# A change to a kernel

A Trainium2 kernel in Tile for eight cores. Each change is traced through the code before it is run; then its result is given, and at the end why.

## The inputs

From the reference program:

~~~python
kernel_name = 'mk_macaron_d1_jaxref_r8_1e8380'
~~~

The reference program's inputs, by name, type and shape, before any split over the cores:

~~~text
L0_attn_x: bfloat16 [32, 256, 128]
L0_attn_in_w1: bfloat16 [512, 128]
L0_attn_conv_w1: bfloat16 [256, 1, 4]
L0_attn_conv_b1: bfloat16 [256]
L0_attn_xp_w1: bfloat16 [40, 256]
L0_attn_dtp_w1: bfloat16 [256, 8]
L0_attn_dtp_b1: bfloat16 [256]
L0_attn_A_log1: bfloat16 [256, 16]
L0_attn_Dvec1: bfloat16 [256]
L0_attn_out_w1: bfloat16 [128, 256]
L0_attn_in_w2: bfloat16 [512, 128]
L0_attn_conv_w2: bfloat16 [256, 1, 4]
L0_attn_conv_b2: bfloat16 [256]
L0_attn_xp_w2: bfloat16 [40, 256]
L0_attn_dtp_w2: bfloat16 [256, 8]
L0_attn_dtp_b2: bfloat16 [256]
L0_attn_A_log2: bfloat16 [256, 16]
L0_attn_Dvec2: bfloat16 [256]
L0_attn_out_w2: bfloat16 [128, 256]
L0_ffn_gate_w: bfloat16 [8, 128]
L0_ffn_wg: bfloat16 [8, 512, 128]
L0_ffn_wu: bfloat16 [8, 512, 128]
L0_ffn_wd: bfloat16 [8, 128, 512]
~~~

## The kernel

This version passes the check below.

~~~python
import numpy as np
from concourse import mybir
import concourse.bass as bass
AF = mybir.ActivationFunctionType
ALU = mybir.AluOpType
AX = mybir.AxisListType
BF = mybir.dt.bfloat16
F32 = mybir.dt.float32
NB, L, H = 4, 256, 128
E, I = 8, 512
DI, NS, K = 256, 16, 4
P = 128
def input_shard_spec():
    return {"L0_attn_x": (("core_a", "core_b", "hbm"), None, None)}
def kernel(tc, ins, outs):
    nc = tc.nc
    V, S, G, T = nc.vector, nc.scalar, nc.gpsimd, nc.tensor
    x_in = ins["L0_attn_x"]
    out = outs[0]
    ident_d = nc.inline_tensor(np.eye(P, dtype=np.float32), name="ident_c")
    anti_d = nc.inline_tensor(np.ascontiguousarray(np.eye(P, dtype=np.float32)[::-1]), name="anti_c")
    from contextlib import ExitStack
    es = ExitStack()
    cp = es.enter_context(tc.sbuf_pool(name="const", bufs=1))
    wp = es.enter_context(tc.sbuf_pool(name="work", bufs=2))
    pp = es.enter_context(tc.psum_pool(name="ps", bufs=2))
    dp = es.enter_context(tc.tile_pool(name="dram", bufs=2, space=bass.MemoryType.DRAM))
    ph = {}
    def psum(shape, dt=F32):
        return pp.tile(shape, dt, name="mm", tag="mm")
    identf = cp.tile([P, P], F32, name="identf")
    antif = cp.tile([P, P], F32, name="antif")
    ident = cp.tile([P, P], BF, name="ident")
    anti = cp.tile([P, P], BF, name="anti")
    nc.sync.dma_start(out=identf[:], in_=ident_d[:, :])
    nc.scalar.dma_start(out=antif[:], in_=anti_d[:, :])
    V.tensor_copy(ident[:], identf[:])
    V.tensor_copy(anti[:], antif[:])
    ebase = cp.tile([P, 4, 8], F32, name="ebase")
    V.memset(ebase[:], float(np.e))
    ones1 = cp.tile([P, 1], F32, name="ones1")
    V.memset(ones1[:], 1.0)
    mhalf = cp.tile([P, 2], F32, name="mhalf")
    V.memset(mhalf[:], -0.5)
    x_sb = []
    for b in range(NB):
        xb = cp.tile([P, 2, H], BF, name=f"xb{b}")
        xf = cp.tile([P, 2, H], F32, name=f"xf{b}")
        nc.sync.dma_start(out=xb[:], in_=x_in[b].rearrange("(p k) h -> p k h", k=2))
        V.tensor_copy(xf[:], xb[:])
        x_sb.append(xf)
    gate_n = cp.tile([E, H], BF, name="gate_n")
    nc.sync.dma_start(out=gate_n[:], in_=ins["L0_ffn_gate_w"][:, :])
    gateT = cp.tile([H, E], BF, name="gateT")
    tp = psum([P, 1024], BF)
    T.transpose(tp[:, :E], gate_n[:], ident[:E, :E])
    V.tensor_copy(gateT[:], tp[:, :E])
    wgT = cp.tile([H, E, I], BF, name="wgT")
    wuT = cp.tile([H, E, I], BF, name="wuT")
    wdT = cp.tile([P, E, 4, H], BF, name="wdT")
    def load_expert(e):
        wgn = ph['w'].tile([P, 4, H], BF, name="wgn", bufs=3)
        wun = ph['w'].tile([P, 4, H], BF, name="wun", bufs=3)
        wdn = ph['w'].tile([H, I], BF, name="wdn", bufs=3)
        nc.sync.dma_start(out=wgn[:], in_=ins["L0_ffn_wg"][e].rearrange("(p c) h -> p c h", c=4))
        nc.scalar.dma_start(out=wun[:], in_=ins["L0_ffn_wu"][e].rearrange("(p c) h -> p c h", c=4))
        nc.sync.dma_start(out=wdn[:], in_=ins["L0_ffn_wd"][e])
        t1 = psum([P, 1024], BF)
        for c in range(4):
            T.transpose(t1[:, c * P:(c + 1) * P], wgn[:, c], ident[:])
        for c in range(4):
            T.transpose(t1[:, 512 + c * P:512 + (c + 1) * P], wun[:, c], ident[:])
        V.tensor_copy(wgT[:, e], t1[:, :512])
        S.copy(wuT[:, e], t1[:, 512:])
        t2 = psum([P, 1024], BF)
        wv = wdn[:].rearrange("h (p c) -> h c p", c=4)
        for c in range(4):
            T.transpose(t2[:, c * P:(c + 1) * P], wv[:, c], ident[:])
        V.tensor_copy(wdT[:, e], t2[:, :512].rearrange("p (c h) -> p c h", c=4))
    M = []
    def load_mamba(s):
        m = {}
        inw = ph['w'].tile([P, 4, H], BF, name="inw")
        nc.sync.dma_start(out=inw[:], in_=ins["L0_attn_in_w" + s].rearrange("(c p) h -> p c h", p=P))
        small = ph['w'].tile([P, 2, 31], BF, name="small")
        for (nm, lo, w) in (("conv_w", 0, 4), ("conv_b", 4, 1), ("dtp_w", 5, 8), ("dtp_b", 13, 1),
                            ("A_log", 14, 16), ("Dvec", 30, 1)):
            a = ins["L0_attn_" + nm + s]
            src = a.rearrange("(c p) -> p c", p=P).unsqueeze(2) if len(a.shape) == 1 else (
                a.rearrange("(c p) o k -> p c (o k)", p=P) if len(a.shape) == 3 else a.rearrange("(c p) k -> p c k", p=P))
            nc.scalar.dma_start(out=small[:, :, lo:lo + w], in_=src, allow_slow_non_contiguous=True)
        smf = cp.tile([P, 2, 31], F32, name="smf" + s)
        V.tensor_copy(smf[:], small[:])
        m["sm"] = smf
        A = cp.tile([P, 2, NS], F32, name="A" + s)
        S.activation(A[:], smf[:, :, 14:30], AF.Exp)
        V.tensor_scalar(A[:], A[:], -1.0, None, ALU.mult)
        m["A"] = A
        xpn = ph['w'].tile([40, DI], BF, name="xpn")
        nc.sync.dma_start(out=xpn[:], in_=ins["L0_attn_xp_w" + s][:, :])
        ouw = ph['w'].tile([P, DI], BF, name="ouw")
        nc.sync.dma_start(out=ouw[:], in_=ins["L0_attn_out_w" + s][:, :])
        cw = ph['w'].tile([P, 2, 4, H], BF, name="cw")
        for h in range(2):
            for k in range(4):
                V.tensor_scalar(cw[:, h, k], inw[:, h], smf[:, h, k:k + 1], None, ALU.mult)
        xiT = cp.tile([H, 2, 4, P], BF, name="xiT" + s)
        t1 = psum([P, 1024], BF)
        for h in range(2):
            for k in range(4):
                T.transpose(t1[:, (h * 4 + k) * P:(h * 4 + k + 1) * P], cw[:, h, k], ident[:])
        S.copy(xiT[:].rearrange("p a b c -> p (a b c)"), t1[:])
        zT = cp.tile([H, 2, P], BF, name="zT" + s)
        outT = cp.tile([P, 2, H], BF, name="outT" + s)
        xpT = cp.tile([P, 2, 40], BF, name="xpT" + s)
        dtT = ph['w'].tile([8, 2, P], BF, name="dtT")
        t2 = psum([P, 1024], BF)
        for h in range(2):
            T.transpose(t2[:, h * P:(h + 1) * P], inw[:, 2 + h], ident[:])
            T.transpose(t2[:, 256 + h * P:256 + (h + 1) * P], ouw[:, h * P:(h + 1) * P], ident[:])
            T.transpose(t2[:, 512 + h * 40:512 + (h + 1) * 40], xpn[:, h * P:(h + 1) * P], ident[:40, :40])
            T.transpose(t2[:8, 640 + h * P:640 + (h + 1) * P], small[:, h, 5:13], ident[:])
        V.tensor_copy(zT[:].rearrange("p a b -> p (a b)"), t2[:, :256])
        V.tensor_copy(outT[:].rearrange("p a b -> p (a b)"), t2[:, 256:512])
        V.tensor_copy(xpT[:].rearrange("p a b -> p (a b)"), t2[:, 512:592])
        V.tensor_copy(dtT[:].rearrange("p a b -> p (a b)"), t2[:8, 640:896])
        t3 = psum([P, 512])
        for h in range(2):
            T.matmul(t3[:, h * 256:(h + 1) * 256], xpn[:8, h * P:(h + 1) * P], dtT[:].rearrange("p a b -> p (a b)"),
                     start=True, stop=True)
        wdt = cp.tile([P, 2, DI], BF, name="wdt" + s)
        V.tensor_copy(wdt[:].rearrange("p a b -> p (a b)"), t3[:])
        dD = cp.tile([P, 2, P], BF, name="dD" + s)
        for h in range(2):
            V.tensor_scalar(dD[:, h], ident[:], smf[:, h, 30:31], None, ALU.mult)
        m.update(xiT=xiT, zT=zT, outT=outT, xpT=xpT, wdt=wdt, dD=dD)
        M.append(m)
    def layernorm(b):
        xf = x_sb[b]
        st = wp.tile([P, 2, 6], F32, name="st", bufs=4)
        mv = wp.tile([P, 2, 2], F32, name="mv", bufs=4)
        rs = wp.tile([P, 2], F32, name="rs", bufs=4)
        xn = wp.tile([P, 2, H], BF, name="xn", bufs=4)
        for k in range(2):
            V.bn_stats(st[:, k], xf[:, k])
            V.bn_aggr(mv[:, k], st[:, k])
        V.tensor_scalar(rs[:], mv[:, :, 1], 1e-5, None, ALU.add)
        G.tensor_tensor(rs[:], rs[:], mhalf[:], ALU.pow)
        for k in range(2):
            V.tensor_scalar(xn[:, k], xf[:, k], mv[:, k, 0:1], rs[:, k:k + 1], ALU.subtract, ALU.mult)
        return xn
    def route(p):
        xnT = wp.tile([H, 4, P], BF, name="xnT", bufs=2)
        tx = psum([P, 1024], BF)
        for i in range(2):
            xn = layernorm(2 * p + i)
            for k in range(2):
                T.transpose(tx[:, (2 * i + k) * P:(2 * i + k + 1) * P], xn[:, k], ident[:])
        S.copy(xnT[:].rearrange("p a b -> p (a b)"), tx[:, :512])
        lg_ps = psum([P, 512])
        for k in range(4):
            T.matmul(lg_ps[:, k * 8:(k + 1) * 8], xnT[:, k], gateT[:], start=True, stop=True)
        sh = [P, 4, 8]
        lg = wp.tile(sh, F32, name="lg")
        V.tensor_copy(lg[:].rearrange("p a b -> p (a b)"), lg_ps[:, :32])
        srt = wp.tile(sh, F32, name="srt")
        for k in range(4):
            V.max(srt[:, k], lg[:, k])
        d = wp.tile(sh, F32, name="d")
        V.tensor_tensor(d[:], lg[:], srt[:, :, 0:1].broadcast_to(sh), ALU.subtract)
        G.tensor_tensor(d[:], ebase[:], d[:], ALU.pow)
        msk = wp.tile(sh, F32, name="msk")
        V.tensor_tensor(msk[:], lg[:], srt[:, :, 1:2].broadcast_to(sh), ALU.is_ge)
        V.tensor_tensor(d[:], d[:], msk[:], ALU.mult)
        sm = wp.tile([P, 4], F32, name="sm")
        V.reduce_sum(sm[:], d[:], axis=AX.X)
        V.tensor_scalar(sm[:], sm[:], 2.0, None, ALU.mult)
        V.reciprocal(sm[:], sm[:])
        w = wp.tile(sh, BF, name="w")
        V.tensor_tensor(w[:], d[:], sm[:].unsqueeze(2).broadcast_to(sh), ALU.mult)
        wt_ps = psum([P, 1024], BF)
        for k in range(4):
            T.transpose(wt_ps[:8, k * P:(k + 1) * P], w[:, k], ident[:])
        wt = wp.tile([8, 512], BF, name="wt")
        V.tensor_copy(wt[:], wt_ps[:8, :512])
        wt_d = dp.tile([8, 512], BF, name="wt_d")
        nc.sync.dma_start(out=wt_d[:], in_=wt[:])
        wrep = ph['w'].tile([P, 8, 512], BF, name="wrep", bufs=1)
        nc.sync.dma_start(out=wrep[:], in_=wt_d[:].unsqueeze(0).broadcast_to([P, 8, 512]))
        xw = ph['w'].tile([H, 8, 512], BF, name="xw", bufs=2)
        xv = xnT[:].rearrange("p a b -> p (a b)")
        V.tensor_tensor(xw[:], wrep[:], xv.unsqueeze(1).broadcast_to([P, 8, 512]), ALU.mult)
        return xv, xw
    def moe(p, mp, rt):
        xv, xw = rt
        acc = mp.tile([P, 4, H], F32, name="acc", bufs=2)
        for e in range(E):
            for ic in range(4):
                g = mp.tile([P, 512], F32, name="g", bufs=2)
                u = mp.tile([P, 512], F32, name="u", bufs=2)
                T.matmul(g[:], wgT[:, e, ic * P:(ic + 1) * P], xv, start=True, stop=True)
                T.matmul(u[:], wuT[:, e, ic * P:(ic + 1) * P], xw[:, e], start=True, stop=True)
                sg = ph['w'].tile([P, 512], BF, name="sg", bufs=3)
                S.activation(sg[:], g[:], AF.Silu)
                hd = ph['w'].tile([P, 512], BF, name="hd", bufs=3)
                V.tensor_tensor(hd[:], sg[:], u[:], ALU.mult)
                for k in range(4):
                    T.matmul(acc[:, k], hd[:, k * P:(k + 1) * P], wdT[:, e, ic],
                             start=(e == 0 and ic == 0 and k == 0), stop=(e == E - 1 and ic == 3),
                             skip_group_check=True)
                yield
        for i in range(2):
            xb = x_sb[2 * p + i]
            V.tensor_tensor(xb[:], xb[:], acc[:, 2 * i:2 * i + 2], ALU.add)
        yield
    D = []
    for r in range(2):
        D.append(dict(
            xc=cp.tile([P, 2, 2, 512], BF, name=f"xc{r}"), sz=cp.tile([P, 2, 2, 512], BF, name=f"sz{r}"),
            dl=cp.tile([P, 2, 2, 512], F32, name=f"dl{r}"), ds=cp.tile([P, 2, 512], F32, name=f"ds{r}"),
            du=cp.tile([P, 2, 2, 512], BF, name=f"du{r}"), cbu=cp.tile([P, 2, 512], BF, name=f"cbu{r}"),
            bc=dp.tile([32, 2, 512], BF, name=f"bc{r}", bufs=1)))
    ones16 = cp.tile([16, P], BF, name="ones16")
    V.memset(ones16[:], 1.0)
    def pre(p):
        c0 = p * 256
        xns = [layernorm(2 * p + i) for i in range(2)]
        yield
        for r in range(2):
            m, d = M[r], D[r]
            sm = m["sm"]
            tx = psum([P, 2, 2, P])
            for i in range(2):
                for k in range(2):
                    T.matmul(tx[:, k, i], xns[i][:, k if r == 0 else 1 - k], ident[:] if r == 0 else anti[:],
                             start=True, stop=True)
            xT = wp.tile([H, 2, 2, 2 + P], BF, name="xT")
            G.memset(xT[:, :, :, 0:2], 0.0)
            S.copy(xT[:, :, :, 2:], tx[:])
            yield
            for h in range(2):
                xc_ps = psum([P, 2, 2, P])
                for q in range(2):
                    for tap in range(4):
                        o = q - 3 + tap
                        T.matmul(xc_ps[:, q], m["xiT"][:, h, tap], xT[:, o % 2, :, 2 + o // 2:2 + o // 2 + P],
                                 start=(tap == 0), stop=(tap == 3))
                S.activation(d["xc"][:, h, :, c0:c0 + 256], xc_ps[:].rearrange("p a b c -> p a (b c)"), AF.Silu,
                             bias=sm[:, h, 4:5])
                z_ps = psum([P, 2, 2, P])
                for q in range(2):
                    T.matmul(z_ps[:, q], m["zT"][:, h], xT[:, q, :, 2:], start=True, stop=True)
                S.activation(d["sz"][:, h, :, c0:c0 + 256], z_ps[:].rearrange("p a b c -> p a (b c)"), AF.Silu)
                yield
            xs = [d["xc"][:, kk, :, c0:c0 + 256] for kk in range(2)]
            bc_ps = psum([P, 2, 256])
            for kk in range(2):
                T.matmul(bc_ps[:32], m["xpT"][:, kk, 8:40], xs[kk], start=(kk == 0), stop=(kk == 1))
            bc = wp.tile([32, 2, 256], BF, name="bc")
            S.copy(bc[:], bc_ps[:32])
            nc.sync.dma_start(out=d["bc"][:, :, c0:c0 + 256], in_=bc[:])
            c_ps = psum([P, 512])
            for kk in range(2):
                T.matmul(c_ps[:16, :256], m["xpT"][:, kk, 24:40], d["xc"][:, kk, 0, c0:c0 + 256],
                         start=(kk == 0), stop=(kk == 1))
            cb = wp.tile([16, 256], BF, name="cb")
            V.tensor_tensor(cb[:], bc[:16, 0], c_ps[:16, :256], ALU.mult)
            yield
            cb_ps = psum([P, 512])
            T.matmul(cb_ps[:, :256], ones16[:], cb[:], start=True, stop=True)
            cbr = wp.tile([P, 256], BF, name="cbr", bufs=4)
            S.copy(cbr[:], cb_ps[:, :256])
            d[f"cbr{p}"] = cbr
            yield
    def gates(p, r):
        c0 = p * 256
        m, d = M[r], D[r]
        sm = m["sm"]
        for h in range(2):
            dl_ps = psum([P, 2, 256])
            for kk in range(2):
                T.matmul(dl_ps[:], m["wdt"][:, kk, h * P:(h + 1) * P], d["xc"][:, kk, :, c0:c0 + 256],
                         start=(kk == 0), stop=(kk == 1))
            lo = wp.tile([P, 2, 256], F32, name="lo")
            V.tensor_scalar(lo[:], dl_ps[:], sm[:, h, 13:14], 30.0, ALU.add, ALU.min)
            S.activation(lo[:], lo[:], AF.Exp)
            S.activation(lo[:], lo[:], AF.Ln, bias=ones1[:])
            dl = d["dl"][:, h, :, c0:c0 + 256]
            V.scalar_tensor_tensor(dl, dl_ps[:], sm[:, h, 13:14], lo[:], ALU.add, ALU.max)
            V.tensor_tensor(d["du"][:, h, :, c0:c0 + 256], dl, d["xc"][:, h, :, c0:c0 + 256], ALU.mult)
            G.tensor_tensor(d["ds"][:, h, c0:c0 + 256], d["dl"][:, h, 0, c0:c0 + 256], d["dl"][:, h, 1, c0:c0 + 256],
                            ALU.add)
            G.tensor_tensor(d["cbu"][:, h, c0:c0 + 256], d["du"][:, h, 0, c0:c0 + 256], d[f"cbr{p}"][:], ALU.mult)
    def core(r, sp):
        m, d = M[r], D[r]
        A = m["A"]
        ygs = []
        for h in range(2):
            y_ps = sp.tile([P, 2, 512], F32, name="y", bufs=1)
            T.matmul(y_ps[:, 0], m["dD"][:, h], d["xc"][:, h, 0], start=True, stop=False)
            T.matmul(y_ps[:, 1], m["dD"][:, h], d["xc"][:, h, 1], start=True, stop=False)
            for q in range(8):
                n0 = 2 * q
                br = ph['w'].tile([P, 2, 2, 512], BF, name="br", bufs=3)
                cr = ph['w'].tile([P, 2, 2, 512], BF, name="cr", bufs=3)
                nc.sync.dma_start(out=br[:], in_=d["bc"][n0:n0 + 2].unsqueeze(0).broadcast_to([P, 2, 2, 512]))
                nc.sync.dma_start(out=cr[:, :, 1], in_=d["bc"][16 + n0:18 + n0, 1].unsqueeze(0).broadcast_to([P, 2, 512]))
                nc.sync.dma_start(out=cr[:, :, 0, 0:511],
                                  in_=d["bc"][16 + n0:18 + n0, 0, 1:512].unsqueeze(0).broadcast_to([P, 2, 511]))
                pd = ph['w'].tile([P, 2, 512], F32, name="pd", bufs=3)
                ao = ph['w'].tile([P, 2, 512], BF, name="ao", bufs=3)
                ae = ph['w'].tile([P, 2, 512], BF, name="ae", bufs=3)
                for n in range(2):
                    sc = A[:, h, n0 + n:n0 + n + 1]
                    S.activation(ao[:, n], d["dl"][:, h, 1], AF.Exp, scale=sc)
                    S.activation(pd[:, n], d["ds"][:, h], AF.Exp, scale=sc)
                    S.activation(ae[:, n, 0:511], d["dl"][:, h, 0, 1:512], AF.Exp, scale=sc)
                G.memset(pd[:].rearrange("p n (b j) -> p n b j", b=NB)[:, :, :, 0:1], 0.0)
                G.memset(ae[:].rearrange("p n (b j) -> p n b j", b=NB)[:, :, :, 127:128], 0.0)
                z = ph['w'].tile([P, 2, 2, 512], BF, name="z", bufs=2)
                V.tensor_tensor(z[:], br[:], d["du"][:, h].unsqueeze(1).broadcast_to([P, 2, 2, 512]), ALU.mult)
                v = ph['w'].tile([P, 2, 512], BF, name="v", bufs=2)
                V.tensor_tensor(v[:], ao[:], z[:, :, 0], ALU.mult)
                db = sp.tile([P, 2, 512], F32, name="db", bufs=2)
                for n in range(2):
                    T.matmul(db[:, n], ident[:], z[:, n, 1], start=True, stop=False)
                    T.matmul(db[:, n], ident[:], v[:, n], start=False, stop=True)
                hs = ph['w'].tile([P, 2, 512], BF, name="hs", bufs=3)
                V.tensor_tensor_scan(hs[:].rearrange("p a b -> p (a b)"), pd[:].rearrange("p a b -> p (a b)"),
                                     db[:].rearrange("p a b -> p (a b)"), 0.0, ALU.mult, ALU.add)
                to = ph['w'].tile([P, 2, 512], BF, name="to", bufs=3)
                t1 = ph['w'].tile([P, 2, 512], BF, name="t1", bufs=2)
                te = ph['w'].tile([P, 2, 512], BF, name="te", bufs=3)
                G.tensor_tensor(to[:], hs[:], cr[:, :, 1], ALU.mult)
                V.tensor_tensor(t1[:], hs[:], ae[:], ALU.mult)
                G.tensor_tensor(te[:, :, 0:511], t1[:, :, 0:511], cr[:, :, 0, 0:511], ALU.mult)
                for n in range(2):
                    last = q == 7 and n == 1
                    T.matmul(y_ps[:, 1], ident[:], to[:, n], start=False, stop=last)
                    T.matmul(y_ps[:, 0, 1:512], ident[:], te[:, n, 0:511], start=False, stop=False, skip_group_check=True)
            T.matmul(y_ps[:, 0], ident[:], d["cbu"][:, h], start=False, stop=True)
            yg = ph['w'].tile([P, 2, 512], BF, name="yg", bufs=3)
            V.tensor_tensor(yg[:], y_ps[:], d["sz"][:, h], ALU.mult)
            ygs.append(yg)
        for p in range(2):
            o_ps = psum([P, 4, H])
            for i in range(2):
                for k in range(2):
                    for h in range(2):
                        c = (2 * p + i) * P
                        T.matmul(o_ps[:, 2 * i + k], ygs[h][:, k, c:c + P], m["outT"][:, h], start=(h == 0), stop=(h == 1))
            for i in range(2):
                xb = x_sb[2 * p + i]
                V.tensor_tensor(xb[:], xb[:], o_ps[:, 2 * i:2 * i + 2], ALU.add)
    def finish(b):
        mine = cp.tile([P, 2 * H], BF, name=f"mine{b}")
        V.tensor_copy(mine[:], x_sb[b][:].rearrange("p a b -> p (a b)"))
        every = ph['w'].tile([P, 8, 2 * H], BF, name="every", bufs=1)
        with tc.collective(replica_groups=[list(range(8))], shared_outs=[every[:]], sems=1) as cc:
            (recv,) = cc.sems
            cc.remote_dma_broadcast_einops(every[:], mine[:], remote_sem=recv, repeat="R p f -> S p R f")
            cc.wait_inc(recv, 16, acquire=[every[:]])
        ov = out.rearrange("(r b) (p k) h -> b p r (k h)", b=NB, k=2)
        nc.sync.dma_start(out=ov[b], in_=every[:])
    def drain(*gens):
        live = list(gens)
        while live:
            for g in list(live):
                try:
                    next(g)
                except StopIteration:
                    live.remove(g)
    with tc.psum_pool(name="moe1", bufs=2) as mp, tc.sbuf_pool(name="moe1s", bufs=2) as ph["w"]:
        rt = [route(0)]
        m0 = moe(0, mp, rt[0])
        for e in range(E):
            load_expert(e)
            for _ in range(4):
                next(m0)
        rt.append(route(1))
        drain(m0)
        load_mamba("1")
        load_mamba("2")
        drain(moe(1, mp, rt[1]), pre(0))
    drain(pre(1))
    with tc.psum_pool(name="ssm", bufs=1, reuse_waits="tile") as sp, tc.sbuf_pool(name="ssms", bufs=2, reuse_waits="tile") as ph["w"]:
        for r in range(2):
            for p in range(2):
                gates(p, r)
        for r in range(2):
            core(r, sp)
    with tc.psum_pool(name="moe2", bufs=2, reuse_waits="tile") as mp, tc.sbuf_pool(name="moe2s", bufs=2, reuse_waits="tile") as ph["w"]:
        for p in range(2):
            drain(moe(p, mp, route(p)))
            for i in range(2):
                finish(2 * p + i)
    es.close()
~~~

## The check

Each version is built for the chip and then run in the instruction-level simulator with its race detector on. The run must end, and the outputs must be finite and agree with the reference within bounds. A version can fail by a data race, a semaphore race, a deadlock, NaN or inf, wrong values, a read of memory that it has not written, or a refusal by the build. The simulator fills memory that was never written with NaN and refuses most reads of bytes that still belong to an earlier tile. Tile gives a tile its slot at its first write; tiles of one tag take their slots in the order in which the code first writes them, while other ready work may be reordered; a deadlock over slots is found when the kernel is built.

## Change 1, to the kernel above

~~~diff
--- before.py
+++ after.py
@@ -36,12 +36,12 @@
     nc.scalar.dma_start(out=antif[:], in_=anti_d[:, :])
     V.tensor_copy(ident[:], identf[:])
     V.tensor_copy(anti[:], antif[:])
-    ebase = cp.tile([P, 4, 8], F32, name="ebase")
-    V.memset(ebase[:], float(np.e))
     ones1 = cp.tile([P, 1], F32, name="ones1")
     V.memset(ones1[:], 1.0)
-    mhalf = cp.tile([P, 2], F32, name="mhalf")
+    mhalf = cp.tile([P, 4], F32, name="mhalf")
     V.memset(mhalf[:], -0.5)
+    sel_d = nc.inline_tensor(np.repeat(np.eye(8, dtype=np.float32)[:, :, None], P, axis=2), name="sel_c")
+    sel = cp.tile([8, 8, P], BF, name="sel")
     x_sb = []
     for b in range(NB):
         xb = cp.tile([P, 2, H], BF, name=f"xb{b}")
@@ -135,27 +135,27 @@
             V.tensor_scalar(dD[:, h], ident[:], smf[:, h, 30:31], None, ALU.mult)
         m.update(xiT=xiT, zT=zT, outT=outT, xpT=xpT, wdt=wdt, dD=dD)
         M.append(m)
-    def layernorm(b):
-        xf = x_sb[b]
-        st = wp.tile([P, 2, 6], F32, name="st", bufs=4)
-        mv = wp.tile([P, 2, 2], F32, name="mv", bufs=4)
-        rs = wp.tile([P, 2], F32, name="rs", bufs=4)
-        xn = wp.tile([P, 2, H], BF, name="xn", bufs=4)
-        for k in range(2):
-            V.bn_stats(st[:, k], xf[:, k])
+    def layernorm(p):
+        st = wp.tile([P, 4, 6], F32, name="st")
+        mv = wp.tile([P, 4, 2], F32, name="mv")
+        rs = wp.tile([P, 4], F32, name="rs")
+        xn = wp.tile([P, 4, H], BF, name="xn", bufs=3)
+        for k in range(4):
+            V.bn_stats(st[:, k], x_sb[2 * p + k // 2][:, k % 2])
+        for k in range(4):
             V.bn_aggr(mv[:, k], st[:, k])
         V.tensor_scalar(rs[:], mv[:, :, 1], 1e-5, None, ALU.add)
         G.tensor_tensor(rs[:], rs[:], mhalf[:], ALU.pow)
-        for k in range(2):
-            V.tensor_scalar(xn[:, k], xf[:, k], mv[:, k, 0:1], rs[:, k:k + 1], ALU.subtract, ALU.mult)
+        for k in range(4):
+            V.tensor_scalar(xn[:, k], x_sb[2 * p + k // 2][:, k % 2], mv[:, k, 0:1], rs[:, k:k + 1],
+                            ALU.subtract, ALU.mult)
         return xn
-    def route(p):
-        xnT = wp.tile([H, 4, P], BF, name="xnT", bufs=2)
+    def route(p, fast):
+        xnT = wp.tile([H, 4, P], BF, name="xnT")
         tx = psum([P, 1024], BF)
-        for i in range(2):
-            xn = layernorm(2 * p + i)
-            for k in range(2):
-                T.transpose(tx[:, (2 * i + k) * P:(2 * i + k + 1) * P], xn[:, k], ident[:])
+        xn = layernorm(p)
+        for k in range(4):
+            T.transpose(tx[:, k * P:(k + 1) * P], xn[:, k], ident[:])
         S.copy(xnT[:].rearrange("p a b -> p (a b)"), tx[:, :512])
         lg_ps = psum([P, 512])
         for k in range(4):
@@ -166,30 +166,39 @@
         srt = wp.tile(sh, F32, name="srt")
         for k in range(4):
             V.max(srt[:, k], lg[:, k])
-        d = wp.tile(sh, F32, name="d")
-        V.tensor_tensor(d[:], lg[:], srt[:, :, 0:1].broadcast_to(sh), ALU.subtract)
-        G.tensor_tensor(d[:], ebase[:], d[:], ALU.pow)
-        msk = wp.tile(sh, F32, name="msk")
-        V.tensor_tensor(msk[:], lg[:], srt[:, :, 1:2].broadcast_to(sh), ALU.is_ge)
-        V.tensor_tensor(d[:], d[:], msk[:], ALU.mult)
-        sm = wp.tile([P, 4], F32, name="sm")
-        V.reduce_sum(sm[:], d[:], axis=AX.X)
-        V.tensor_scalar(sm[:], sm[:], 2.0, None, ALU.mult)
-        V.reciprocal(sm[:], sm[:])
+        df = wp.tile([P, 4], F32, name="df")
+        V.tensor_tensor(df[:], srt[:, :, 0], srt[:, :, 1], ALU.subtract)
+        S.activation(df[:], df[:], AF.Tanh, scale=0.5)
+        m1 = wp.tile(sh, F32, name="m1")
+        V.tensor_tensor(m1[:], lg[:], srt[:, :, 0:1].broadcast_to(sh), ALU.is_ge)
+        m2 = wp.tile(sh, F32, name="m2")
+        V.tensor_tensor(m2[:], lg[:], srt[:, :, 1:2].broadcast_to(sh), ALU.is_ge)
+        w2 = wp.tile([P, 4], F32, name="w2")
+        V.tensor_scalar(w2[:], df[:], -0.25, 0.25, ALU.mult, ALU.add)
+        V.tensor_scalar(df[:], df[:], 0.5, None, ALU.mult)
+        V.tensor_tensor(m1[:], m1[:], df[:].unsqueeze(2).broadcast_to(sh), ALU.mult)
+        V.tensor_tensor(m2[:], m2[:], w2[:].unsqueeze(2).broadcast_to(sh), ALU.mult)
         w = wp.tile(sh, BF, name="w")
-        V.tensor_tensor(w[:], d[:], sm[:].unsqueeze(2).broadcast_to(sh), ALU.mult)
+        V.tensor_tensor(w[:], m1[:], m2[:], ALU.add)
         wt_ps = psum([P, 1024], BF)
         for k in range(4):
             T.transpose(wt_ps[:8, k * P:(k + 1) * P], w[:, k], ident[:])
         wt = wp.tile([8, 512], BF, name="wt")
         V.tensor_copy(wt[:], wt_ps[:8, :512])
-        wt_d = dp.tile([8, 512], BF, name="wt_d")
-        nc.sync.dma_start(out=wt_d[:], in_=wt[:])
-        wrep = ph['w'].tile([P, 8, 512], BF, name="wrep", bufs=1)
-        nc.sync.dma_start(out=wrep[:], in_=wt_d[:].unsqueeze(0).broadcast_to([P, 8, 512]))
         xw = ph['w'].tile([H, 8, 512], BF, name="xw", bufs=2)
         xv = xnT[:].rearrange("p a b -> p (a b)")
-        V.tensor_tensor(xw[:], wrep[:], xv.unsqueeze(1).broadcast_to([P, 8, 512]), ALU.mult)
+        if fast < E:
+            wt_d = dp.tile([8, 512], BF, name="wt_d")
+            nc.sync.dma_start(out=wt_d[:], in_=wt[:])
+            wrep = ph['w'].tile([P, 8, 512], BF, name="wrep", bufs=1)
+            nc.sync.dma_start(out=wrep[:, fast:], in_=wt_d[fast:].unsqueeze(0).broadcast_to([P, 8 - fast, 512]))
+        for e in range(E):
+            if e < fast:
+                wr_ps = psum([P, 512])
+                T.matmul(wr_ps[:], sel[:, e], wt[:], start=True, stop=True)
+                V.tensor_tensor(xw[:, e], wr_ps[:], xv, ALU.mult)
+            else:
+                G.tensor_tensor(xw[:, e], wrep[:, e], xv, ALU.mult)
         return xv, xw
     def moe(p, mp, rt):
         xv, xw = rt
@@ -222,17 +231,19 @@
             bc=dp.tile([32, 2, 512], BF, name=f"bc{r}", bufs=1)))
     ones16 = cp.tile([16, P], BF, name="ones16")
     V.memset(ones16[:], 1.0)
-    def pre(p):
+    xns = {}
+    def pre(p, r):
         c0 = p * 256
-        xns = [layernorm(2 * p + i) for i in range(2)]
-        yield
-        for r in range(2):
+        if r == 0:
+            xns[p] = layernorm(p)
+            yield
+        if True:
             m, d = M[r], D[r]
             sm = m["sm"]
             tx = psum([P, 2, 2, P])
             for i in range(2):
                 for k in range(2):
-                    T.matmul(tx[:, k, i], xns[i][:, k if r == 0 else 1 - k], ident[:] if r == 0 else anti[:],
+                    T.matmul(tx[:, k, i], xns[p][:, 2 * i + (k if r == 0 else 1 - k)], ident[:] if r == 0 else anti[:],
                              start=True, stop=True)
             xT = wp.tile([H, 2, 2, 2 + P], BF, name="xT")
             G.memset(xT[:, :, :, 0:2], 0.0)
@@ -291,6 +302,7 @@
             G.tensor_tensor(d["ds"][:, h, c0:c0 + 256], d["dl"][:, h, 0, c0:c0 + 256], d["dl"][:, h, 1, c0:c0 + 256],
                             ALU.add)
             G.tensor_tensor(d["cbu"][:, h, c0:c0 + 256], d["du"][:, h, 0, c0:c0 + 256], d[f"cbr{p}"][:], ALU.mult)
+            yield
     def core(r, sp):
         m, d = M[r], D[r]
         A = m["A"]
@@ -301,7 +313,7 @@
             T.matmul(y_ps[:, 1], m["dD"][:, h], d["xc"][:, h, 1], start=True, stop=False)
             for q in range(8):
                 n0 = 2 * q
-                br = ph['w'].tile([P, 2, 2, 512], BF, name="br", bufs=3)
+                br = ph['w'].tile([P, 2, 2, 512], BF, name="br", bufs=2)
                 cr = ph['w'].tile([P, 2, 2, 512], BF, name="cr", bufs=3)
                 nc.sync.dma_start(out=br[:], in_=d["bc"][n0:n0 + 2].unsqueeze(0).broadcast_to([P, 2, 2, 512]))
                 nc.sync.dma_start(out=cr[:, :, 1], in_=d["bc"][16 + n0:18 + n0, 1].unsqueeze(0).broadcast_to([P, 2, 512]))
@@ -317,9 +329,9 @@
                     S.activation(ae[:, n, 0:511], d["dl"][:, h, 0, 1:512], AF.Exp, scale=sc)
                 G.memset(pd[:].rearrange("p n (b j) -> p n b j", b=NB)[:, :, :, 0:1], 0.0)
                 G.memset(ae[:].rearrange("p n (b j) -> p n b j", b=NB)[:, :, :, 127:128], 0.0)
-                z = ph['w'].tile([P, 2, 2, 512], BF, name="z", bufs=2)
+                z = ph['w'].tile([P, 2, 2, 512], BF, name="z", bufs=3)
                 V.tensor_tensor(z[:], br[:], d["du"][:, h].unsqueeze(1).broadcast_to([P, 2, 2, 512]), ALU.mult)
-                v = ph['w'].tile([P, 2, 512], BF, name="v", bufs=2)
+                v = ph['w'].tile([P, 2, 512], BF, name="v", bufs=3)
                 V.tensor_tensor(v[:], ao[:], z[:, :, 0], ALU.mult)
                 db = sp.tile([P, 2, 512], F32, name="db", bufs=2)
                 for n in range(2):
@@ -329,7 +341,7 @@
                 V.tensor_tensor_scan(hs[:].rearrange("p a b -> p (a b)"), pd[:].rearrange("p a b -> p (a b)"),
                                      db[:].rearrange("p a b -> p (a b)"), 0.0, ALU.mult, ALU.add)
                 to = ph['w'].tile([P, 2, 512], BF, name="to", bufs=3)
-                t1 = ph['w'].tile([P, 2, 512], BF, name="t1", bufs=2)
+                t1 = ph['w'].tile([P, 2, 512], BF, name="t1", bufs=3)
                 te = ph['w'].tile([P, 2, 512], BF, name="te", bufs=3)
                 G.tensor_tensor(to[:], hs[:], cr[:, :, 1], ALU.mult)
                 V.tensor_tensor(t1[:], hs[:], ae[:], ALU.mult)
@@ -338,8 +350,9 @@
                     last = q == 7 and n == 1
                     T.matmul(y_ps[:, 1], ident[:], to[:, n], start=False, stop=last)
                     T.matmul(y_ps[:, 0, 1:512], ident[:], te[:, n, 0:511], start=False, stop=False, skip_group_check=True)
+                yield
             T.matmul(y_ps[:, 0], ident[:], d["cbu"][:, h], start=False, stop=True)
-            yg = ph['w'].tile([P, 2, 512], BF, name="yg", bufs=3)
+            yg = ph['w'].tile([P, 2, 512], BF, name="yg", bufs=2)
             V.tensor_tensor(yg[:], y_ps[:], d["sz"][:, h], ALU.mult)
             ygs.append(yg)
         for p in range(2):
@@ -370,28 +383,34 @@
                     next(g)
                 except StopIteration:
                     live.remove(g)
+    from itertools import chain
     with tc.psum_pool(name="moe1", bufs=2) as mp, tc.sbuf_pool(name="moe1s", bufs=2) as ph["w"]:
-        rt = [route(0)]
+        sel_f = ph["w"].tile([8, 8, P], F32, name="sel_f", bufs=1)
+        nc.scalar.dma_start(out=sel_f[:], in_=sel_d[:, :, :])
+        G.tensor_copy(sel[:], sel_f[:])
+        load_expert(0)
+        rt = [route(0, 3)]
         m0 = moe(0, mp, rt[0])
-        for e in range(E):
+        for e in range(1, E):
             load_expert(e)
             for _ in range(4):
                 next(m0)
-        rt.append(route(1))
+        rt.append(route(1, 0))
         drain(m0)
         load_mamba("1")
         load_mamba("2")
-        drain(moe(1, mp, rt[1]), pre(0))
-    drain(pre(1))
+        drain(moe(1, mp, rt[1]), pre(0, 0))
+    drain(pre(1, 0))
     with tc.psum_pool(name="ssm", bufs=1, reuse_waits="tile") as sp, tc.sbuf_pool(name="ssms", bufs=2, reuse_waits="tile") as ph["w"]:
-        for r in range(2):
-            for p in range(2):
-                gates(p, r)
-        for r in range(2):
-            core(r, sp)
+        drain(gates(0, 0), gates(1, 0))
+        c0 = core(0, sp)
+        next(c0)
+        next(c0)
+        drain(chain(pre(0, 1), pre(1, 1), gates(0, 1), gates(1, 1)), c0)
+        drain(core(1, sp))
     with tc.psum_pool(name="moe2", bufs=2, reuse_waits="tile") as mp, tc.sbuf_pool(name="moe2s", bufs=2, reuse_waits="tile") as ph["w"]:
         for p in range(2):
-            drain(moe(p, mp, route(p)))
+            drain(moe(p, mp, route(p, 3 - 3 * p)))
             for i in range(2):
                 finish(2 * p + i)
     es.close()
~~~

### Trace

1. The hunks in order.
 - Constants: `ebase` goes, `mhalf` widens to [P,4], and DRAM `sel_d` [8,8,128] and SBUF `sel` (bf16, 2048 B per partition) arrive.
 - `layernorm(p)`: handles two batches at once; `st`/`mv`/`rs` take 2 slots, `xn` [P,4,H] takes 3.
 - `route(p, fast)`: tanh weights; experts below `fast` use `wr_ps` (tag `mm`), the others use `wrep` on G.
 - `pre(p, r)`: one direction per call, with `xns[p]` shared between directions.
 - `gates` and `core` become generators.
 - Core pool: `br` 3→2, `z`/`v`/`t1` 2→3, `yg` 3→2.
 - Driver: `sel_f` load, expert 0 before the route, direction 1's `pre`/`gates` interleaved with core 0.

2. Who writes `sel` before the matmul? `sel_f` is filled by `nc.scalar.dma_start(out=sel_f[:], in_=sel_d[:, :, :])`, then `G.tensor_copy(sel[:], sel_f[:])` writes all 8×8×128. Both precede `route(0, 3)` in code, so Tile orders them. np.repeat gives sel[k,e,m] = 1 when k = e. `T.matmul(wr_ps[:], sel[:, e], wt[:])` has K=8, M=128, N=512, so wr_ps[m,n] = wt[e,n], exactly the broadcast row. The output is 2 KiB, one bank. The V multiply has one PSUM input (`wr_ps`) and one SBUF input (`xv`), which is within the Trainium skill's limit of one PSUM tensor input for VectorE.

3. `wrep` with fast=3: the DMA writes `wrep[:, 3:]` (5 rows) from `wt_d[3:]`, and G reads e=3..7 only. With fast=0 all 8 rows are written and read. Experts 0..2 of `xw` come from V and 3..7 from G, so all 8 are filled. G touches only SBUF in that branch, as it must. In the last phase `3 - 3 * p` gives 3, then 0. No unwritten row is read.

4. Routing algebra. Let t = tanh((l1−l2)/2). The old weight at the top was 0.5/(1+e^−(l1−l2)) = 0.25+0.25t; the second was 0.25−0.25t. The new code takes `w2` = −0.25t+0.25 before `df` is halved in place. The top element gets 0.5t + 0.25 − 0.25t = 0.25+0.25t; the second gets `w2`; the rest get 0. On a tie t=0 and both receive 0.25, as before. `max` fills `srt` in descending order, as the old code also assumed through indices 0 and 1. Shapes are [P,4] and [P,4,8]. The values agree.

5. `layernorm`: `x_sb[2 * p + k // 2][:, k % 2]` for k=0..3 visits (0,0),(0,1),(1,0),(1,1), and `tx` column k·128 matches the old (2i+k). `rs` and `mhalf` are both [P,4]. In `pre`, `xns[p][:, 2 * i + ...]` has i and k in the same layout. Direction 1 now reads an `xn` saved before core 0's addition to `x_sb`. The old `pre` also normalised before both cores, so this keeps the value.

6. Does a three-slot `xn` lose a live tile or lock? First writes: route(0) #1, route(1) #2, pre(0,0) #3, pre(1,0) #4. #1 ends at route 0's transposes, so #4 takes its slot. #3 and #4 live until pre(0,1) and pre(1,1). No new `xn` is wanted before the last phase's #5, and #2 is free by then. #6 finds #3 or #4 released, since both readers are earlier in code. Nothing waits on a later tile. `cbr` has four tiles over the run and four slots, and `d[f"cbr{p}"]` is per direction dictionary.

7. First phase driver. `load_expert(0)` comes first, then trips e=1..7 load expert e and step `m0` four times, consuming experts 0..6 (28 of 33 yields). `drain(m0)` runs expert 7 and the residual. Each expert's weights are written before use. `mm` has 2 slots: `tx`, `lg_ps`, `wt_ps` and three `wr_ps` are each evacuated by S or V without needing a later `mm` tile.

8. Interleaving. `next(c0)` twice covers q=0,1 of h=0. Core 0 then has 14 yields left. The chain yields 5+5 in `pre` (one after `xT`, two in h, one after `cb`, one after `cbr`) and 2+2 in `gates`, 14 in all. Either order finishes. Core 0 reads `D[0]`, written by pre(0,0), pre(1,0), gates(0,0), gates(1,0), all drained earlier. The chain writes `D[1]`, separate tiles, including DRAM `bc1`. Core 1 starts only after the drain, so its reads follow every `D[1]` write. The closure variable `c0` in the driver does not leak into `pre` or `gates`, which assign their own.

9. PSUM and slots in that phase. `y` takes 2 banks, `db` 4, `mm` 2: eight. An open `y_ps` group sits in its own banks, so starts in `mm` tiles cannot clear its bits. `pre` never asks for a tile of `sp`. Could `yg` at two slots lock? Core 0 holds h=0 and h=1, then `o_ps` releases both; core 1's first `yg` is written later. `br` at two slots: q+2's DMA waits for V's `z` of q, which needs no later `br`. The sync queue also carries `bc1` stores, but the data they wait for comes from `S.copy(bc...)`, which does not depend on a later load of core 0. No cycle forms.

10. Space in the core phase is the tight item, with 32 B padding.
 - Constants: identities and small ones 1600, `sel` 2048, xb/xf 6144, gate 288, expert weights 24576, two mambas 10304, two `D` 53248, `ones16` 256, `mine` 2048: 100512.
 - Work: st/mv/rs 320, xn 3072, xnT 2048, lg/srt/df/m1/m2/w2/w 1280, wt 2048, xT 2112, bc 2048, cb 1024, cbr 2048, lo 4096: 20096.
 - Core pool: br 8192, cr 12288, pd 12288, ao/ae 12288, z 12288, v/hs/to/t1/te 30720, yg 4096: 92160.
 - Sum 212768 B against about 208 KiB, leaving almost no margin. It fits on this count, even with `mine` charged in full. The skill's figure is approximate and any hidden reservation is not printed, so the margin remains a risk. The first phase's pool is about 53.5 KB and closes easily.

11. New engine operations: Tanh on [P,4] SBUF with immediate scale, G copies and multiplies in SBUF, and `w` as an elementwise bf16 add rather than an accumulation. All are legal.

12. Weighing: no ordering, value or coverage fault was found. The riskiest new access is pre(0,1)'s late read of `xns[0]`, closed by `xn = wp.tile([P, 4, H], BF, name="xn", bufs=3)` and the count in step 6. The remaining doubt is a build refusal over the thin margin. The forecast is a pass.

Verdict before the run: it passes the check (chance of passing: 77 in 100).

### Result

The version passed the check.

## Why change 1 passed

A near version read memory that it had not written, or went out of bounds:

~~~text
concourse.bass_interp.WorkerFailure: Worker process crashed during simulation: 1 (exit code 1), 2 (exit code 1), 3 (exit code 1), 4 (exit code 1), 5 (exit code 1), 6 (exit code 1), 7 (exit code 1), 8 (exit code 1)
Worker 1 raised RuntimeError: Attempt to read data for sbuf tensor sel_117 (id: 12) accessed memory that's uninitialized
(The other workers' errors are in this exception's `raised`, and on stderr.)
~~~

From that version to this one:

~~~diff
--- before.py
+++ after.py
@@ -386,9 +386,9 @@
     from itertools import chain
     with tc.psum_pool(name="moe1", bufs=2) as mp, tc.sbuf_pool(name="moe1s", bufs=2) as ph["w"]:
-        load_expert(0)
-        rt = [route(0, 3)]
         sel_f = ph["w"].tile([8, 8, P], F32, name="sel_f", bufs=1)
         nc.scalar.dma_start(out=sel_f[:], in_=sel_d[:, :, :])
         G.tensor_copy(sel[:], sel_f[:])
+        load_expert(0)
+        rt = [route(0, 3)]
         m0 = moe(0, mp, rt[0])
         for e in range(1, E):
~~~

The new read that could most easily have broken is `T.matmul(wr_ps[:], sel[:, e], wt[:], start=True, stop=True)`, issued inside `route(0, 3)` for experts 0 to 2. `sel` is allocated with the constants but filled only in the driver.

`nc.scalar.dma_start(out=sel_f[:], in_=sel_d[:, :, :])` and then `G.tensor_copy(sel[:], sel_f[:])` now stand before `rt = [route(0, 3)]`. All 8×8×128 elements have a writer ahead of the read, and Tile turns that into a wait.

The near version holds the same lines with `route(0, 3)` placed above them. Tile takes dependencies from traced order, so the matmul had no earlier writer to wait for; the later copy could only be ordered after it as an overwrite. Its message names `sel_117` as uninitialized. The message does not name the reading instruction; it can only be this matmul, the sole reader of `sel` in the code.

The deciding rule, that each instruction's dependencies come from accesses already traced, rests on the code order together with that message.

The trace in hindsight. The forecast was right. Step 2 decided it: it asked who writes `sel` before the matmul and closed on "Both precede `route(0, 3)` in code", the very order the near version lacks. The recounts agree: 28 of 33 yields, 14 against 14, eight PSUM banks, four `xn` first writes before the last phase, and 100512 + 20096 + 92160 = 212768 B, just within the limit of about 208 KiB.

The result settles the space doubt of step 10, where the limit was approximate, and the slot questions of steps 6 and 9. Step 12 names the late read of `xns[0]` as riskiest; the near run shows the `sel` fill is at least as delicate. Nothing here ran on a chip.

To carry over. When a change adds a constant tile that is filled in the driver and read inside a helper, find the first call of that helper and check that every filling line is traced above it.
